# A change to a kernel

A Trainium2 kernel in raw Bass. Each change is traced through the code before it is run; then its result is given, and at the end why.

## The inputs

From the reference program:

~~~python
kernel_name = 'mk_seq_preln_d1_jaxref_r8_125019'
_drawn_inputs = setup_inputs
def setup_inputs(seed: int=0):
    np.random.seed(seed)
    _w = jnp.asarray
    def _L0_attn_setup():
        import jax, jax.numpy as jnp
        import numpy as np
        B, S, HID = (1, 256, 512)
        NH, NKV = (32, 8)
        HD = HID // NH
        GROUPS = NH // NKV
        ROPE_THETA = 10000.0
        def _rope_cos_sin(seq_len, head_dim, dtype=jnp.float32):
            inv_freq = 1.0 / ROPE_THETA ** (jnp.arange(0, head_dim, 2, dtype=jnp.float32) / head_dim)
            t = jnp.arange(seq_len, dtype=jnp.float32)
            freqs = jnp.outer(t, inv_freq)
            emb = jnp.concatenate([freqs, freqs], axis=-1)
            return (jnp.cos(emb).astype(dtype), jnp.sin(emb).astype(dtype))
        def _rotate_half(x):
            x1, x2 = jnp.split(x, 2, axis=-1)
            return jnp.concatenate([-x2, x1], axis=-1)
        def _apply_rope(x, cos, sin):
            return x * cos[None, None] + _rotate_half(x) * sin[None, None]
        key = jax.random.key(seed)
        k1, k2, k3, k4, k5 = jax.random.split(key, 5)
        return {'hidden_states': jax.random.normal(k1, (B, S, HID), jnp.float32), 'Wq': jax.random.normal(k2, (NH * HD, HID), jnp.float32) * 0.02, 'Wk': jax.random.normal(k3, (NKV * HD, HID), jnp.float32) * 0.02, 'Wv': jax.random.normal(k4, (NKV * HD, HID), jnp.float32) * 0.02, 'Wo': jax.random.normal(k5, (HID, NH * HD), jnp.float32) * 0.02}
    _L0_attn_in = _L0_attn_setup()
    def _L0_ffn_setup():
        import jax, jax.numpy as jnp
        import numpy as np
        HIDDEN = 512
        INTER = 1376
        key = jax.random.key(seed)
        k0, k1, k2, k3 = jax.random.split(key, 4)
        scale_h = 1.0 / np.sqrt(HIDDEN)
        scale_i = 1.0 / np.sqrt(INTER)
        return {'x': jax.random.normal(k0, (4, 32, HIDDEN), dtype=jnp.float32), 'w_gate': jax.random.normal(k1, (INTER, HIDDEN), dtype=jnp.float32) * scale_h, 'w_up': jax.random.normal(k2, (INTER, HIDDEN), dtype=jnp.float32) * scale_h, 'w_down': jax.random.normal(k3, (HIDDEN, INTER), dtype=jnp.float32) * scale_i}
    _L0_ffn_in = _L0_ffn_setup()
    _d = {'L0_attn_hidden_states': _L0_attn_in['hidden_states'], 'L0_attn_Wq': _L0_attn_in['Wq'], 'L0_attn_Wk': _L0_attn_in['Wk'], 'L0_attn_Wv': _L0_attn_in['Wv'], 'L0_attn_Wo': _L0_attn_in['Wo'], 'L0_ffn_w_gate': _L0_ffn_in['w_gate'], 'L0_ffn_w_up': _L0_ffn_in['w_up'], 'L0_ffn_w_down': _L0_ffn_in['w_down']}
    _x0 = _d['L0_attn_hidden_states']
    _d['L0_attn_hidden_states'] = jax.random.normal(jax.random.fold_in(jax.random.key(seed), 1), (2, 1024, 512), dtype=_x0.dtype)
    del _x0
    return _d
def setup_inputs(seed=0):
    import zlib
    import numpy as np
    out = dict(_drawn_inputs(seed))
    spreads = {}
    factors = {'L0_attn_Wq': 8.0, 'L0_attn_Wk': 8.0, 'L0_attn_Wv': 2.691, 'L0_attn_Wo': 2.788}
    for name, (base, spread) in spreads.items():
        noise = np.random.default_rng([zlib.crc32(name.encode()), seed]).standard_normal(out[name].shape)
        drawn = base * np.exp(spread * noise) if base else spread * noise
        out[name] = jnp.asarray(drawn.astype(out[name].dtype))
    for name, factor in factors.items():
        out[name] = (out[name] * factor).astype(out[name].dtype)
    return out
~~~

## The kernel

This version passes the check below. Parts that the changes do not touch are left out, as marked.

~~~python
from contextlib import ExitStack
import concourse.bass as bass
from concourse import mybir
ALU = mybir.AluOpType
ACT = mybir.ActivationFunctionType
F32 = mybir.dt.float32
F32R = mybir.dt.float32r
BF16 = mybir.dt.bfloat16
P = 128
HID = 512
KT = HID // P
BATCH, SEQ = 2, 1024
TOK = BATCH * SEQ
TT = TOK // P
ST = SEQ // P
NH, NKV = 32, 8
HD = HID // NH
GH = NH // NKV
QROWS, KROWS = NH * HD, NKV * HD
QK = QROWS + KROWS
QKV = QK + KROWS
QKT = QK // P
NG = BATCH * NKV
PARTS = 3
# ... lines 25 to 28 left out
CT = 4
CW = CT * P
EPS = 1e-5
SCALE = HD ** -0.5
NEG = -3.0e38
def wait(engine, sem, value):
    if not (isinstance(value, int) and value <= 0):
        engine.wait_ge(sem, value)
def wait_apart(engine, sem, value, passed):
    if not (isinstance(value, int) and value <= 0):
        engine.wait_ge(sem, value)
        if not isinstance(value, int):
            engine.sem_inc(passed, 1)
# ... lines 42 to 54 left out
def exists(t):
    return not isinstance(t, int) or 0 <= t < TT
def earlier(t, s):
    return t // 2 if isinstance(t, int) else (t - s) // 2
class Between:
    def __init__(self, nc, ctx):
        self.nc, self.ctx = nc, ctx
    def sb(self, name, shape, dt):
        return self.ctx.enter_context(self.nc.sbuf_tensor(name, shape, dt))
    def sem(self, name):
        return self.ctx.enter_context(self.nc.semaphore(name))
class ForB(Between):
    SLOTS = 3
    LOADS = PARTS * (PARTS + 1) + 1
    def __init__(self, nc, ctx):
        super().__init__(nc, ctx)
        self.v_all = self.sb("v_all", [P, NG, ST, 2 * HD], F32)
        self.parts = self.sb("parts", [P, PARTS, QKT, TOK], BF16)
        self.q_stack = [self.sb(f"q_stack{s}", [P, GH, SEQ], BF16) for s in range(self.SLOTS)]
        self.k_stack = [self.sb(f"k_stack{s}", [P, SEQ], BF16) for s in range(self.SLOTS)]
        self.mask = self.sb("mask", [P, SEQ], BF16)
        self.future = self.sb("future", [P, P], BF16)
        self.ident = self.sb("ident", [P, P], BF16)
        self.v_here = [self.sb(f"v_here{s}", [P, ST, 2 * HD], F32) for s in range(self.SLOTS)]
        self.parts_out = [self.sem(f"parts_out{b}") for b in range(BATCH)]
        self.stack_in = [self.sem(f"stack_in{s}") for s in range(self.SLOTS)]
    def constants(self, pool, ones_set, mask_set, ident_set):
# ... lines 82 to 86 left out
        pool.affine_select(out=self.mask[:, SEQ - P:], in_=self.mask[:, SEQ - P:], compare_op=ALU.is_ge, fill=NEG,
# ... lines 88 to 93 left out
    def load(self, sp, n, slot, q_parts, k_parts):
        done = self.stack_in[slot]
        rows = 0
        for m in range(PARTS):
            for r in range(PARTS - m):
                sp.dma_start(self.q_stack[slot][rows:rows + HD, :, :],
                             q_parts[m, bass.ds(n * GH * HD, GH * HD), :].rearrange("(h d) t -> d h t", d=HD)
                             ).then_inc(done, 16)
                sp.dma_start(self.k_stack[slot][rows:rows + HD, :], k_parts[r, bass.ds(n * HD, HD), :]).then_inc(done, 16)
                rows += HD
# ... lines 104 to 132 stand in the diff
        self.up_hi = self.sb("up_hi", [P, 2 * KT, INTER], F32R)
        self.up_lo = self.sb("up_lo", [P, 2 * KT, INTER], F32R)
# ... lines 135 to 141 stand in the diff
            return ctx.enter_context(nc.sbuf_tensor(name, shape, dt))
        def ps(name, shape):
# ... lines 144 to 150 stand in the diff
        sin = sb("a_sin", [P, TT, HD], F32)
        ident = sb("a_ident", [P, P], F32)
        x_in = sb("a_x_in", [P, 2, HID], F32)
# ... lines 154 to 158 left out
        xn = sb("a_xn", [P, 2, HID], F32)
        xn_hi = sb("a_xn_hi", [P, 2, HID], F32R)
        xn_lo = sb("a_xn_lo", [P, 2, HID], F32R)
# ... lines 162 to 165 left out
        xt_ps = ps("a_xt_ps", [P, 2, HID])
# ... lines 167 to 200 left out
        def store(engine, b):
            for done in (part0_done, part1_done, part2_done):
                engine.wait_ge(done, ST * (b + 1))
            for m in range(PARTS):
                at = bass.ds(b * SEQ, SEQ)
                engine.dma_start(q_parts[m, b * QROWS:(b + 1) * QROWS, :].rearrange("(c p) t -> p c t", p=P),
                                 parts[:, m, 0:QROWS // P, at]).then_inc(parts_out[b], 16)
                engine.dma_start(k_parts[m, b * KROWS:(b + 1) * KROWS, :],
                                 parts[:, m, QROWS // P, at]).then_inc(parts_out[b], 16)
        @block.sync
        def _(sp):
            sp.dma_start(x_in[:, 0, :], x[0:P, :]).then_inc(x_loaded[0], 16)
            sp.dma_start(x_in[:, 1, :], x[P:2 * P, :]).then_inc(x_loaded[1], 16)
            for k in range(KT):
                wait(sp, w_lo_ready, k - 1)
                sp.dma_start(w_raw[:, k % 2, :], wqkv_t[k * P:(k + 1) * P, :]).then_inc(weights_in[k % 2], 16)
            for b in range(BATCH):
                sp.dma_start(cos[:, b * ST:(b + 1) * ST, :], cos_t.rearrange("(t p) d -> p t d", p=P)).then_inc(tables_in, 16)
                sp.dma_start(sin[:, b * ST:(b + 1) * ST, :], sin_t.rearrange("(t p) d -> p t d", p=P)).then_inc(tables_in, 16)
            def load(t, s):
                sp.wait_ge(xn_done, t - 1)
                sp.dma_start(x_in[:, s, :], x[tok(t), :]).then_inc(x_loaded[s], 16)
# ... lines 223 to 231 left out
            sp.wait_ge(v_done, ST)
# ... lines 233 to 258 left out
        def _(act):
# ... lines 260 to 263 left out
            def hi(t, s):
                act.wait_ge(xt_done, t + 1)
                wait(act, qkv_done, t - 1)
                act.activation(xn_hi[:, s, :], xt_ps[:, s, :], ACT.Copy).then_inc(xn_hi_done, 1)
            def values(t, s):
                act.wait_ge(sin_done, 2 * t + 2)
                src = qkv_ps[:, s, QK:QKV].rearrange("p (g d) -> p g d", d=HD)
                act.activation(v_all[:, bass.ds(group_row(t), NKV), tile_of(t), 0:HD], src, ACT.Copy).then_inc(v_done, 1)
# ... lines 272 to 275 left out
            def first_parts(t, s):
                act.wait_ge(rt_done, t + 1)
                act.activation(parts[:, 0, :, tok(t)], rt_ps[:, 0:QK].rearrange("p (c t) -> p c t", c=QKT),
                               ACT.Copy).then_inc(part0_done, 1)
            def second_part(t, s):
                act.wait_ge(rest_done, t + 1)
                act.activation(parts[:, 1, :, tok(t)], rest[:, s, :].rearrange("p (c t) -> p c t", c=QKT),
                               ACT.Copy).then_inc(part1_done, 1)
            def step(t, s):
# ... lines 285 to 290 left out
                if isinstance(t, int) and t == -2:
                    for k in range(KT):
                        act.wait_ge(weights_in[k % 2], 16 * (k // 2 + 1))
                        act.activation(w_hi[:, k, :], w_raw[:, k % 2, :], ACT.Copy).then_inc(w_hi_ready, 1)
# ... lines 295 to 302 left out
        def _(dve):
# ... lines 304 to 314 left out
            def normalise(t, s):
                dve.wait_ge(std_done, t + 1)
                dve.reciprocal(rstd[:, s, :], std[:, s, :]).then_inc(rstd_done, 1)
                dve.wait_ge(rstd_done, t + 1)
                wait(dve, xt_done, t - 1)
                dve.tensor_scalar(xn[:, s, :], x_in[:, s, :], mean_var[:, s, 0:1], rstd[:, s, :],
                                  ALU.subtract, ALU.mult).then_inc(xn_done, 1)
# ... lines 322 to 325 left out
            def rotate(t, s):
# ... lines 327 to 330 left out
                dve.tensor_tensor(by_cos[:, s, :].rearrange("p (h d) -> p h d", d=HD), heads,
                                  cos[:, bass.ds(t, 1), :].to_broadcast([P, n, HD]),
                                  ALU.mult).then_inc(cos_done, 1)
                to = by_sin[:, s, :].rearrange("p (h d) -> p h d", d=HD)
                half = HD // 2
                for a, b in ((0, half), (half, 0)):
                    dve.tensor_tensor(to[:, :, a:a + half], heads[:, :, b:b + half],
                                      sin[:, bass.ds(t, 1), a:a + half].to_broadcast([P, n, half]),
                                      ALU.mult).then_inc(sin_done, 1)
# ... lines 340 to 367 left out
        def _(pe):
# ... lines 369 to 394 left out
            def step(t, s):
                if exists(t + 1):
                    x_transposes(t + 1, 1 - s)
                if exists(t - 2):
                    r_transposes(t - 2, s)
                if exists(t):
                    if isinstance(t, int) and t == 0:
                        pe.wait_ge(w_lo_ready, KT)
# ... lines 403 to 405 left out
def phase_b(nc, q_parts, k_parts, for_b, wo_t, for_c, o_vals, o_sums, recips):
    UNITS = GH * ST
    AHEAD = 6
    TURN = 2
    SLOTS, LOADS = for_b.SLOTS, for_b.LOADS
    HALF = SEQ // 2
    CHUNKS = [(hf, j) for hf in range(2) for j in range((hf + 1) * ST // 2)]
    NC = len(CHUNKS)
# ... lines 414 to 420 stand in the diff
            self.n, self.slot, self.turn = SLOTS * p + k, k % SLOTS, p + k // SLOTS
        def next(self, by=1):
            return At(self.p, self.k + by)
        def has(self, by=1):
            return not isinstance(self.n, int) or self.n + by < NG
    def start_of(c):
        hf, j = CHUNKS[c]
        q0 = max(hf * HALF, j * P)
        return q0, (hf + 1) * HALF - q0
    def unit_of(u):
        return ST - 1 - u // GH, u % GH
    def banks_of(u):
        wide = unit_of(u)[0] >= ST // 2
# ... lines 434 to 440 left out
    def plan():
        events = [("u", 1, u) for u in range(AHEAD, UNITS)]
        events += [("u", 2, u) for u in range(TURN)] + [("t", 1, 0)] + [("u", 2, u) for u in range(TURN, AHEAD)]
        cost = [P * (unit_of(u)[0] + 1) + 90 if kind == "u" else P for kind, _, u in events]
        work = [start_of(c)[1] + 100 for c in range(NC) for _ in range(GH)]
        out, e, done, made = [], 0, 0, 0
        for wk in work:
            made += wk
            here = []
            while e < len(events) and (done + cost[e] / 2) * sum(work) <= made * sum(cost):
                here.append(events[e])
                done += cost[e]
                e += 1
            out.append(here)
        out[-1] += events[e:]
# ... lines 456 to 461 stand in the diff
            for k in range(1, SLOTS + 1):
                step(At(p, k))
        for n in range(NG - 3, NG):
            step(At(n // SLOTS, n % SLOTS))
    with ExitStack() as ctx:
        def sb(name, shape, dt):
            return ctx.enter_context(nc.sbuf_tensor(name, shape, dt))
        def ps(name, shape, dt=F32):
            return ctx.enter_context(nc.psum_tensor(name, shape, dt))
        def sem(name):
            return ctx.enter_context(nc.semaphore(name))
# ... lines 473 to 480 stand in the diff
        maxima = sb("b_maxima", [P, SLOTS, UNITS], F32)
# ... lines 482 to 488 stand in the diff
        turn_ps = max_ps[0:PARTS * UNITS, 0:P // 2].bitcast(BF16)
        scores_max = sem("b_scores_max")
        max_read = sem("b_max_read")
        neg_done = sem("b_neg_done")
        turned = sem("b_turned")
        turn_copied = sem("b_turn_copied")
        neg_in = sem("b_neg_in")
        scores_exp = sem("b_scores_exp")
# ... lines 497 to 511 stand in the diff
        def _(sp):
            def neg_rows(g):
                sp.wait_ge(turn_copied, g.n + 1)
# ... lines 515 to 554 stand in the diff
                mx, rs, ng = maxima[:, g.slot, :], max_rest, neg_max
                base = SPLIT * g.n
                pool.wait_ge(max_read, UNITS * (g.n + 1))
                wait_apart(pool, turned, g.n, pool_passed)
                pool.tensor_scalar(ng[:, 0, :], mx, -1.0, None, ALU.mult).then_inc(neg_done, 1)
# ... lines 560 to 562 left out
                pool.tensor_scalar(ng[:, 1, :], rs[:, 0, :], -1.0, None, ALU.mult).then_inc(neg_done, 1)
                wait_apart(pool, neg_done, base + 3, pool_passed)
                pool.tensor_tensor(rs[:, 1, :], rs[:, 0, :], ng[:, 1, :], ALU.add).then_inc(neg_done, 1)
                wait_apart(pool, neg_done, base + 4, pool_passed)
                pool.tensor_scalar(ng[:, 2, :], rs[:, 1, :], -1.0, None, ALU.mult).then_inc(neg_done, 1)
            split(At(0, 0))
# ... lines 569 to 574 stand in the diff
        @block.scalar
        def _(act):
            def copy_turn(g):
                act.wait_ge(turned, g.n + 1)
                wait(act, neg_in, 16 * PARTS * g.n)
# ... lines 580 to 587 stand in the diff
                    for h in range(GH):
                        i = c * GH + h
                        act.wait_ge(scores_exp, GH * NC * g.n + i + 1)
                        if h == 0:
                            wait(act, pv_done, NC * g.n + c - PRING + 1)
                        if i == TURN_AT and g.has(1):
                            copy_turn(g.next(1))
                        act.activation(probs[:, c % PRING, h, 0:w], exp_ps[:, i % ERING, 0:w], ACT.Exp,
                                       scale=SCALE).then_inc(exp_done, 1)
                    if c == 1 and not (isinstance(g.n, int) and g.n == 0):
                        copy_o(g.next(-1), 1)
                    if c == ST // 2 + 1:
                        copy_o(g, 0)
            copy_turn(At(0, 0))
            over_groups(act, step)
            copy_o(At(0, NG - 1), 1)
        @block.vector
        def _(dve):
            def unit(g, u):
                i, h = unit_of(u)
                w = P * (i + 1)
                b0 = HALF * banks_of(u)[0]
                dve.wait_ge(scores_max, UNITS * g.n + u + 1)
                wait_apart(dve, max_read, UNITS * g.n + u - 3, dve_passed)
                dve.tensor_tensor_reduce(masked[:, u % 4, 0:w], max_ps[:, b0:b0 + w], mask[:, SEQ - w:], 1.0, NEG,
                                         ALU.add, ALU.max, maxima[:, g.slot, h * ST + i:h * ST + i + 1]).then_inc(max_read, 1)
            for u in range(UNITS):
                unit(At(0, 0), u)
# ... lines 616 to 625 stand in the diff
            over_groups(dve, step)
        @block.tensor
        def _(pe):
            def stacked(g):
                pe.wait_ge(stack_in[g.slot], 16 * LOADS * (g.turn + 1))
            def max_scores(g, u):
# ... lines 632 to 638 left out
                b0 = HALF * banks_of(u)[0]
                for k0 in range(0, w, HALF):
                    n = min(HALF, w - k0)
                    mm = pe.matmul(max_ps[:, b0 + k0:b0 + k0 + n], q_stack[g.slot][0:STACK, h, i * P:(i + 1) * P],
# ... lines 643 to 649 left out
            def exp_scores(g, c, h):
                hf, j = CHUNKS[c]
# ... lines 652 to 655 left out
                wait(pe, exp_done, GH * NC * g.n + i - ERING + 1)
# ... lines 657 to 661 left out
            def times_values(g, c):
                hf, j = CHUNKS[c]
                q0, w = start_of(c)
                pe.wait_ge(exp_done, GH * (NC * g.n + c + 1))
                if j == 0:
                    wait(pe, o_copied, 2 * g.n + hf)
# ... lines 668 to 696 left out
def split_weights(pool, pieces, loaded, hi_ready, lo_ready):
    def load(k):
        wait(pool, lo_ready, k - 1)
        pool.dma_start(pieces[k][1], pieces[k][0]).then_inc(loaded[k % 2], 16)
    load(0)
    for k, (_, raw, hi, lo) in enumerate(pieces):
        if k + 1 < len(pieces):
            load(k + 1)
        pool.wait_ge(loaded[k % 2], 16 * (k // 2 + 1))
# ... lines 706 to 708 left out
def phase_c(nc, x, o_vals, o_sums, recips, x1, xn_t, wgu_t, for_c, for_d):
    XRING = 4
    with ExitStack() as ctx:
        def sb(name, shape, dt):
            return ctx.enter_context(nc.sbuf_tensor(name, shape, dt))
        def ps(name, shape):
# ... lines 715 to 729 stand in the diff
        stats = sb("c_stats", [P, 2, 6], F32)
        mean_var = sb("c_mean_var", [P, 2, 2], F32)
        std = sb("c_std", [P, 2, 1], F32)
        rstd = sb("c_rstd", [P, 2, 1], F32)
        xn = sb("c_xn", [P, 2, HID], F32)
        xt_sb = sb("c_xt_sb", [P, 2, HID], F32)
        y_ps = ps("c_y_ps", [P, 2, HID])
        xt_ps = ps("c_xt_ps", [P, 2, HID])
        x_loaded = [sem(f"c_x_loaded{s}") for s in range(2)]
# ... lines 739 to 751 stand in the diff
        x1_done = sem("c_x1_done")
        stats_done = sem("c_stats_done")
        var_done = sem("c_var_done")
# ... lines 755 to 763 left out
        sp_passed = sem("c_sp_passed")
        block = ctx.enter_context(nc.Block())
        def tok(t):
            return bass.ds(t * P, P)
        def twice(s, t):
            return 16 * (t // 2 + 1) if isinstance(t, int) else 8 * (t - s) + 16
        def is_last(t, by=0):
# ... lines 771 to 783 stand in the diff
            def load_piece(t):
                q = piece(t)
                wait_apart(sp, up_lo_ready, t - 2, sp_passed)
                wait_apart(sp, up_loaded, 8 * t, sp_passed)
                sp.dma_start(flat(up_raw, q % 2), wgu_t[bass.ds(q * P, P), :]).then_inc(up_loaded, 16)
            def step(t, s):
                if exists(t + 2):
                    if not isinstance(t, int) or t >= 0:
                        load_o(t + 2, s)
# ... lines 793 to 804 stand in the diff
                    sp.dma_start(for_d.xn_raw[:, :, :], xn_t[:, 0:CW].rearrange("(k p) t -> p k t", p=P)).then_inc(xn_loaded, 16)
            over_tiles(sp, step)
            for s in range(2):
                sp.wait_ge(x1_stored[s], 8 * TT)
                sp.wait_ge(xt_stored[s], 8 * TT)
        @block.gpsimd
# ... lines 811 to 829 stand in the diff
        @block.scalar
# ... lines 831 to 839 stand in the diff
                act.activation(flat(up_hi, q), flat(up_raw, q % 2), ACT.Copy).then_inc(up_hi_ready, 2)
            def std_of(t, s):
                act.wait_ge(var_done, t + 1)
                wait(act, rstd_done, t - 1)
                act.activation(std[:, s, :], mean_var[:, s, 1:2], ACT.Sqrt, bias=eps[:, :]).then_inc(std_done, 1)
            def out(t, s):
                act.wait_ge(xt_done, t + 1)
                if isinstance(t, int):
# ... lines 848 to 850 left out
                act.activation(xt_sb[:, s, :], xt_ps[:, s, :], ACT.Copy).then_inc(xt_copied, 1)
# ... lines 852 to 854 left out
            def store_xt(t, s):
                act.wait_ge(xt_copied, t + 1)
                act.dma_start(xn_t[:, tok(t)].rearrange("(k p) t -> p k t", p=P),
                              xt_sb[:, s, :].rearrange("p (k t) -> p k t", k=KT)).then_inc(xt_stored[s], 16)
            def step(t, s):
                if exists(t + 1):
                    hi(t + 1, 1 - s)
                if exists(t - 2):
                    out(t - 2, s)
                if exists(t - 1):
                    std_of(t - 1, 1 - s)
                    store_x1(t - 1, 1 - s)
                if exists(t - 2):
                    store_xt(t - 2, s)
                if s == 0 and exists(t):
                    piece_hi(t)
                if is_last(t, 1):
                    act.wait_ge(xn_loaded, 16)
                    for k in range(KT):
                        act.activation(for_d.xn_hi[:, 0, k, :], for_d.xn_raw[:, k, :], ACT.Copy).then_inc(xn_hi_done, 1)
            over_tiles(act, step)
        @block.vector
        def _(dve):
# ... lines 878 to 884 stand in the diff
                dve.wait_ge(x_loaded[s], twice(s, t))
                if isinstance(t, int):
                    wait(dve, x1_stored[s], 16 * (t // 2))
# ... lines 888 to 898 left out
            def normalise(t, s):
                dve.wait_ge(std_done, t + 1)
                dve.reciprocal(rstd[:, s, :], std[:, s, :]).then_inc(rstd_done, 1)
                dve.wait_ge(rstd_done, t + 1)
                wait(dve, xt_done, t - 1)
                dve.tensor_scalar(xn[:, s, :], x1_sb[:, s, :], mean_var[:, s, 0:1], rstd[:, s, :],
                                  ALU.subtract, ALU.mult).then_inc(xn_done, 1)
            def step(t, s):
                if exists(t - 1):
                    residual(t - 1, 1 - s)
                    first_moments(t - 1, 1 - s)
                    moments(t - 1, 1 - s)
                if exists(t + 1):
                    lo(t + 1, 1 - s)
# ... lines 913 to 920 stand in the diff
                dve.tensor_tensor(for_d.xn_lo[:, 0, k, :], for_d.xn_raw[:, k, :], for_d.xn_hi[:, 0, k, :].bitcast(F32),
                                  ALU.subtract).then_inc(xn_lo_done, 1)
        @block.tensor
        def _(pe):
            def products(t, s):
                pe.wait_ge(attn_lo_done, t + 1)
                wait(pe, x1_done, t - 1)
                n = 0
                for k in range(KT):
                    for a, w in ((attn_hi, w_hi), (attn_hi, w_lo), (attn_lo, w_hi)):
                        mm = pe.matmul(y_ps[:, s, :], a[:, s, k, :], w[:, k, :], start=(n == 0), stop=(n == 3 * KT - 1))
# ... lines 932 to 939 left out
            def step(t, s):
                if exists(t - 2):
                    x_transposes(t - 2, s)
                if exists(t):
# ... lines 944 to 946 left out
def phase_d(nc, wd_t, x1, xn_t, out, for_d, from_c):
    NCH = TT // CT
    SPLIT_AT = 4
    def rows(i):
        return min(P, INTER - i * P)
    with ExitStack() as ctx:
        def sb(name, shape, dt):
            return ctx.enter_context(nc.sbuf_tensor(name, shape, dt))
        def ps(name, shape):
            return ctx.enter_context(nc.psum_tensor(name, shape, F32))
        def sem(name):
            return ctx.enter_context(nc.semaphore(name))
# ... lines 959 to 970 stand in the diff
        wd_loaded = [sem(f"d_wd_loaded{s}") for s in range(2)]
        wd_hi_ready = sem("d_wd_hi_ready")
        wd_lo_ready = sem("d_wd_lo_ready")
# ... lines 974 to 992 left out
        def is_first(c):
            return isinstance(c, int) and c == 0
        def has_next(c):
            return not isinstance(c, int) or c + 1 < NCH
        def slot(tensor, c, k):
# ... lines 998 to 1003 left out
        def _(sp):
            def load_xn(c):
                wait(sp, xn_lo_done, KT * (c - 1))
                sp.dma_start(xn_raw[:, :, :], xn_t[:, bass.ds(c * CW, CW)].rearrange("(k p) t -> p k t", p=P)).then_inc(xn_in, 16)
            def load_x1(c):
                wait(sp, out_stored, 16 * CT * c)
                sp.dma_start(y_sb[:, :, :], x1[bass.ds(c * CW, CW), :].rearrange("(a p) n -> p a n", p=P)).then_inc(x1_loaded, 16)
            def store(c):
                for a in range(CT):
                    sp.wait_ge(out_done, CT * c + a + 1)
                    sp.dma_start(out[bass.ds(c * CW + a * P, P), :], y_sb[:, a, :]).then_inc(out_stored, 16)
# ... lines 1015 to 1029 left out
        def _(act):
            def split_xn(c, k):
                act.wait_ge(xn_in, 16 * c)
                wait(act, u_done, IT * (c - 1))
                act.activation(slot(xn_hi, c, k), xn_raw[:, k, :], ACT.Copy).then_inc(xn_hi_done, 1)
            def silu(c, i):
# ... lines 1036 to 1039 left out
                act.activation(gate[0:r, i % 2, :], g_ps[0:r, i % 2, :], ACT.Silu).then_inc(gate_done, 1)
            def hi(c, i):
# ... lines 1042 to 1045 left out
                act.activation(h_hi[0:r, i % 2, :], prod[0:r, :], ACT.Copy).then_inc(h_hi_done, 1)
# ... lines 1047 to 1058 left out
        def _(dve):
            def split_xn(c, k):
                dve.wait_ge(xn_hi_done, KT * (c - 1) + k + 1)
# ... lines 1062 to 1064 left out
            def product(c, i):
# ... lines 1066 to 1070 left out
                dve.tensor_tensor(prod[0:r, :], u_ps[0:r, i % 2, :], gate[0:r, i % 2, :], ALU.mult).then_inc(prod_done, 1)
# ... lines 1072 to 1094 left out
        def _(pe):
            def up(c, i, w, bank, done):
                r = rows(i)
                n = 0
                for k in range(KT):
                    cols = slice(i * P, i * P + r)
                    if i == 0:
                        wait(pe, xn_lo_done, 0 if is_first(c) else KT * (c - 1) + k + 1)
# ... lines 1103 to 1105 left out
                mm.then_inc(done, 1)
# ... lines 1107 to 1119 left out
            def chunk(c):
                for i in range(IT):
# ... lines 1122 to 1126 left out
                    elif not is_first(c):
                        down(c - 1, IT - 1)
            over_chunks(pe, chunk)
            down(NCH - 1, IT - 1)
def transformer_layer(nc, x, wqkv_t, wo_t, wgu_t, wd_t, cos_t, sin_t, out):
    q_parts = nc.dram_tensor("q_parts", [PARTS, BATCH * QROWS, SEQ], BF16, kind="Internal").ap()
# ... lines 1133 to 1146 stand in the diff
        phase_d(nc, wd_t, x1, xn_t, out, for_d, for_c)
def kernel(L0_attn_hidden_states, L0_attn_Wq, L0_attn_Wk, L0_attn_Wv, L0_attn_Wo, L0_ffn_w_gate, L0_ffn_w_up,
           L0_ffn_w_down):
# ... lines 1150 to 1152 left out
    inv_freq = (1.0 / np.float32(10000.0) ** (np.arange(0, HD, 2, dtype=np.float32) / np.float32(HD))).astype(np.float32)
    angle = np.outer(np.arange(SEQ, dtype=np.float32), inv_freq).astype(np.float32)
    cos_t = np.concatenate([np.cos(angle), np.cos(angle)], axis=1).astype(np.float32)
    sin_t = np.concatenate([-np.sin(angle), np.sin(angle)], axis=1).astype(np.float32)
    def turned(w):
        return np.ascontiguousarray(np.asarray(w).T)
    arrays = {
        "x": np.ascontiguousarray(np.asarray(L0_attn_hidden_states).reshape(TOK, HID)),
        "wqkv_t": turned(np.concatenate([np.asarray(L0_attn_Wq), np.asarray(L0_attn_Wk), np.asarray(L0_attn_Wv)], axis=0)),
# ... lines 1162 to 1174 left out
~~~

## The check

Each version is built for the chip and then run in the instruction-level simulator with its race detector on. The run must end, and the outputs must be finite and agree with the reference within bounds. A version can fail by a data race, a semaphore race, a deadlock, NaN or inf, wrong values, a read of memory that it has not written, or a refusal by the build. The simulator fills memory that was never written with NaN and refuses most reads of bytes that still belong to an earlier tile. The race detector takes semaphore waits and drains, with what follows from them, as order. Queue order serves between TensorE's matmuls and transposes, except in the row-tile case below; on another engine it does not order a compute instruction's write after an earlier compute instruction's read, whatever the distance. It also counts as data races, when nothing orders them, two engines on one PSUM bank and 32-partition quadrant, reads included; two matmuls from different row tiles of one tiling mode into one bank and quadrant; and two Pool instructions in which different Q7 cores both read or both write the same 16 partitions, the cores being counted from each operand's start partition. A wait on an engine's compute instruction covers its earlier compute instructions. Most reads of SBUF or PSUM bytes last written under another tensor's name are refused, padding included.

## Change 1, to the kernel above

~~~diff
--- before.py
+++ after.py
@@ -104,29 +104,60 @@
         sp.dma_start(self.v_here[slot][:, :, :], self.v_all[:, bass.ds(n, 1), :, :].rearrange("p a j d -> p (a j) d")
                      ).then_inc(done, 16)
 class ForC(Between):
-    CHUNKS = 4
-    CHUNK = SEQ // CHUNKS
+    RING = 4
     def __init__(self, nc, ctx):
         super().__init__(nc, ctx)
         self.w_hi = self.sb("wo_hi", [P, KT, HID], F32R)
         self.w_lo = self.sb("wo_lo", [P, KT, HID], F32R)
-        self.o_in = self.sb("o_in", [P, 2, KT, P], F32)
-        self.r_in = self.sb("r_in", [P, 2, KT, P], F32)
+        self.o_in = self.sb("o_in", [P, self.RING, KT, P], F32)
+        self.o_last = self.sb("o_last", [P, SEQ], F32)
         self.o_loaded = [self.sem(f"o_loaded{s}") for s in range(2)]
-    def load(self, sp, o_vals, recips, t, s):
-        for dst, src in ((self.o_in, o_vals), (self.r_in, recips)):
-            rows = src.rearrange("g r t -> (g r) t")[bass.ds(t // ST * HID, HID), bass.ds(t % ST * P, P)]
-            sp.dma_start(dst[:, s, :, :], rows.rearrange("(k p) t -> p k t", p=P)).then_inc(self.o_loaded[s], 16)
-    def load_sums(self, sp, o_sums, b, sums, loaded):
-        o_sums = o_sums.rearrange("g h t -> (g h) t")
-        for c in range(self.CHUNKS):
-            sp.dma_start(sums[c * NH:(c + 1) * NH, :], o_sums[b * NH:(b + 1) * NH, c * self.CHUNK:(c + 1) * self.CHUNK]
-                         ).then_inc(loaded, 16)
-    def store_recips(self, sp, recips, b, inverted, stored):
-        rows = recips[b * NKV:(b + 1) * NKV, :, :].rearrange("g (h d) t -> (g h) d t", d=HD)
-        for c in range(self.CHUNKS):
-            sp.dma_start(rows[:, :, c * self.CHUNK:(c + 1) * self.CHUNK],
-                         inverted[c * NH:(c + 1) * NH, :].unsqueeze(1).to_broadcast([NH, HD, self.CHUNK])).then_inc(stored, 16)
+    def load(self, sp, o_vals, t, s):
+        rows = o_vals.rearrange("g r t -> (g r) t")[bass.ds(t // ST * HID, HID), bass.ds(t % ST * P, P)]
+        sp.dma_start(self.o_in[:, bass.ds(t % self.RING, 1), :, :].rearrange("p a k t -> p (a k) t"),
+                     rows.rearrange("(k p) t -> p k t", p=P)).then_inc(self.o_loaded[s], 16)
+class Sums:
+    COLS = GH * SEQ // P
+    def __init__(self, nc, ctx, phase, o_vals, o_sums, recips):
+        self.o_vals, self.o_sums, self.recips = o_vals, o_sums, recips
+        self.spread = ctx.enter_context(nc.sbuf_tensor(f"{phase}_sums", [P, self.COLS], F32))
+        self.inverted = ctx.enter_context(nc.sbuf_tensor(f"{phase}_inverted", [P, self.COLS], F32))
+        self.factors = ctx.enter_context(nc.sbuf_tensor(f"{phase}_factors", [P, SEQ], F32))
+        self.sums_out = ctx.enter_context(nc.semaphore(f"{phase}_sums_out"))
+        self.sums_in = ctx.enter_context(nc.semaphore(f"{phase}_sums_in"))
+        self.inverted_done = ctx.enter_context(nc.semaphore(f"{phase}_inverted_done"))
+        self.inverted_out = ctx.enter_context(nc.semaphore(f"{phase}_inverted_out"))
+        self.factors_in = ctx.enter_context(nc.semaphore(f"{phase}_factors_in"))
+        self.scaled = ctx.enter_context(nc.semaphore(f"{phase}_scaled"))
+        self.stored = ctx.enter_context(nc.semaphore(f"{phase}_o_stored"))
+    def group(self, dram, n):
+        return dram[bass.ds(n, 1), :, :]
+    def send(self, sp, o, n, done):
+        sp.dma_start(self.group(self.o_sums, n).rearrange("a h t -> (a h) t"), o[HD:P:2 * HD, :]).then_inc(self.sums_out, 16)
+        sp.wait_ge(self.sums_out, 16 * (done + 1))
+        sp.dma_start(self.spread[:, :], self.group(self.o_sums, n).rearrange("a h (c j) -> (a h c) j", j=self.COLS)
+                     ).then_inc(self.sums_in, 16)
+    def invert(self, dve, done):
+        dve.wait_ge(self.sums_in, 16 * (done + 1))
+        wait(dve, self.inverted_out, 16 * done)
+        dve.reciprocal(self.inverted[:, :], self.spread[:, :]).then_inc(self.inverted_done, 1)
+    def send_inverted(self, sp, n, done):
+        sp.wait_ge(self.inverted_done, done + 1)
+        sp.dma_start(self.group(self.recips, n).rearrange("a h (c j) -> (a h c) j", j=self.COLS), self.inverted[:, :]
+                     ).then_inc(self.inverted_out, 16)
+    def fetch_factors(self, sp, n, done):
+        sp.wait_ge(self.inverted_out, 16 * (done + 1))
+        for h in range(GH):
+            row = self.recips[bass.ds(n, 1), h:h + 1, :].rearrange("a h t -> (a h) t")
+            sp.dma_start(self.factors[h * 2 * HD:(h + 1) * 2 * HD, :], row.to_broadcast([2 * HD, SEQ])).then_inc(self.factors_in, 16)
+    def scale(self, pool, o, done):
+        pool.wait_ge(self.factors_in, 16 * GH * (done + 1))
+        pool.tensor_tensor(o, o, self.factors[:, :], ALU.mult).then_inc(self.scaled, 1)
+    def store(self, sp, o, n, done):
+        sp.wait_ge(self.scaled, done + 1)
+        for h in range(GH):
+            sp.dma_start(self.o_vals[bass.ds(n, 1), h * HD:(h + 1) * HD, :].rearrange("a p t -> (a p) t"),
+                         o[h * 2 * HD:(h * 2 + 1) * HD, :]).then_inc(self.stored, 16)
 class ForD(Between):
     def __init__(self, nc, ctx):
         super().__init__(nc, ctx)
@@ -135,7 +166,7 @@
         self.xn_raw = self.sb("ffn_xn_raw", [P, KT, CW], F32)
         self.xn_hi = self.sb("ffn_xn_hi", [P, 2, KT, CW], F32R)
         self.xn_lo = self.sb("ffn_xn_lo", [P, 2, KT, CW], F32R)
-def phase_a(nc, x, wqkv_t, cos_t, sin_t, q_parts, k_parts, for_b):
+def phase_a(nc, x, wqkv_t, cos_t, sin_t, q_parts, k_parts, for_b, for_c):
     v_all, parts, parts_out = for_b.v_all, for_b.parts, for_b.parts_out
     with ExitStack() as ctx:
         def sb(name, shape, dt):
@@ -144,7 +175,7 @@
             return ctx.enter_context(nc.psum_tensor(name, shape, F32))
         def sem(name):
             return ctx.enter_context(nc.semaphore(name))
-        w_raw = sb("a_w_raw", [P, 2, QKV], F32)
+        w_raw = for_c.o_in[:, :, :, :].rearrange("p (s a) k t -> p s (a k t)", s=2)[:, :, 0:QKV]
         w_hi = sb("a_w_hi", [P, KT, QKV], F32R)
         w_lo = sb("a_w_lo", [P, KT, QKV], F32R)
         cos = sb("a_cos", [P, TT, HD], F32)
@@ -414,7 +445,6 @@
     DIAG = [c for c, (hf, j) in enumerate(CHUNKS) if j * P >= hf * HALF]
     PRING = 4
     ERING = 3
-    STORES = GH + 1
     class At:
         def __init__(self, p, k):
             self.p, self.k = p, k
@@ -456,6 +486,10 @@
         return out
     PLAN = plan()
     TURN_AT = next(i for i, here in enumerate(PLAN) if ("t", 1, 0) in here)
+    def is_first(g):
+        return isinstance(g.n, int) and g.n == 0
+    def is_last(g):
+        return isinstance(g.n, int) and g.n == NG - 1
     def over_groups(engine, step):
         step(At(0, 0))
         with engine.Fori(0, (NG - 4) // SLOTS) as p:
@@ -473,8 +507,7 @@
         q_stack, k_stack, v_here = for_b.q_stack, for_b.k_stack, for_b.v_here
         mask, future, ident = for_b.mask, for_b.future, for_b.ident
         stack_in = for_b.stack_in
-        sums = sb("b_sums", [P, for_c.CHUNK], F32)
-        inverted = sb("b_inverted", [P, for_c.CHUNK], F32)
+        sums = Sums(nc, ctx, "b", o_vals, o_sums, recips)
         wo_raw = sb("b_wo_raw", [P, 2, HID], F32)
         probs = sb("b_probs", [P, PRING, GH, HALF], F32)
         masked = sb("b_masked", [P, 4, SEQ], BF16)
@@ -482,7 +515,7 @@
         max_rest = sb("b_max_rest", [P, 2, UNITS], F32)
         neg_max = sb("b_neg_max", [P, PARTS, UNITS], BF16)
         neg_max_t = sb("b_neg_max_t", [PARTS * UNITS, P], BF16)
-        o_sb = sb("b_o_sb", [P, 2, HALF], F32)
+        o_sb = [sb(f"b_o_sb{s}", [P, SEQ], F32) for s in range(SLOTS)]
         max_ps = ps("b_max_ps", [P, 2 * SEQ])
         exp_ps = ps("b_exp_ps", [P, ERING, HALF])
         o_ps = ps("b_o_ps", [P, HALF])
@@ -497,15 +530,12 @@
         exp_done = sem("b_exp_done")
         pv_done = sem("b_pv_done")
         o_copied = sem("b_o_copied")
-        sums_in = sem("b_sums_in")
-        inverted_done = sem("b_inverted_done")
-        recips_out = sem("b_recips_out")
         wo_loaded = [sem(f"b_wo_loaded{s}") for s in range(2)]
         wo_hi_ready = sem("b_wo_hi_ready")
         wo_lo_ready = sem("b_wo_lo_ready")
         dve_passed = sem("b_dve_passed")
         pool_passed = sem("b_pool_passed")
-        o_stored = [sem(f"b_o_stored{s}") for s in range(2)]
+        o_stored = sums.stored
         block = ctx.enter_context(nc.Block())
         SPLIT = 5
         @block.sync
@@ -515,40 +545,29 @@
                 for m in range(PARTS):
                     sp.dma_start(q_stack[g.slot][STACK + m:STACK + m + 1, :, :].rearrange("m h (i t) -> m (h i) t", t=P),
                                  neg_max_t[m * UNITS:(m + 1) * UNITS, :]).then_inc(neg_in, 16)
-            def store(g, hf):
-                sp.wait_ge(o_copied, 2 * g.n + hf + 1)
-                cols = slice(hf * HALF, (hf + 1) * HALF)
-                for h in range(GH):
-                    sp.dma_start(o_vals[bass.ds(g.n, 1), h * HD:(h + 1) * HD, cols].rearrange("a p t -> (a p) t"),
-                                 o_sb[h * 2 * HD:(h * 2 + 1) * HD, hf, :]
-                                 ).then_inc(o_stored[hf], 16)
-                sp.dma_start(o_sums[bass.ds(g.n, 1), :, cols].rearrange("a h t -> (a h) t"), o_sb[HD:P:2 * HD, hf, :]).then_inc(o_stored[hf], 16)
             def step(g):
-                if isinstance(g.n, int) and g.n == NG - 3:
-                    sp.wait_ge(o_stored[0], 16 * STORES * g.n)
-                    sp.wait_ge(o_stored[1], 16 * STORES * (g.n - 1))
-                    for_c.load_sums(sp, o_sums, 0, sums, sums_in)
-                if isinstance(g.n, int) and g.n == NG - 1:
-                    sp.wait_ge(inverted_done, 1)
-                    for_c.store_recips(sp, recips, 0, inverted, recips_out)
+                last = g.next(-1)
                 if g.has(2):
                     wait(sp, pv_done, NC * g.n)
                     g2 = g.next(2)
                     for_b.load(sp, g2.n, g2.slot, q_parts, k_parts)
-                if not (isinstance(g.n, int) and g.n == 0):
-                    store(g.next(-1), 1)
-                store(g, 0)
+                if not is_first(g):
+                    sp.wait_ge(o_copied, 2 * g.n)
+                    sums.send(sp, o_sb[last.slot], last.n, last.n)
+                    sums.send_inverted(sp, last.n, last.n)
+                    sums.fetch_factors(sp, last.n, last.n)
                 if g.has(1):
                     neg_rows(g.next(1))
+                if not is_first(g):
+                    sp.wait_ge(o_stored, 16 * GH * g.n)
+                    sums.store(sp, o_sb[last.slot], last.n, last.n)
+            sp.sem_inc(o_stored, 16 * GH)
             neg_rows(At(0, 0))
             sp.wait_ge(for_b.parts_out[1], 16 * 2 * PARTS)
             over_groups(sp, step)
-            sp.wait_ge(recips_out, 16 * for_c.CHUNKS)
+            sp.wait_ge(o_stored, 16 * GH * NG)
             for t in range(2):
-                for_c.load(sp, o_vals, recips, t, t)
-            store(At(0, NG - 1), 1)
-            sp.wait_ge(o_stored[0], 16 * STORES * NG)
-            sp.wait_ge(o_stored[1], 16 * STORES * NG)
+                for_c.load(sp, o_vals, t, t)
         @block.gpsimd
         def _(pool):
             def split(g):
@@ -569,6 +588,9 @@
             split_weights(pool, [(wo_t[k * P:(k + 1) * P, :], wo_raw[:, k % 2, :], for_c.w_hi[:, k, :], for_c.w_lo[:, k, :])
                                  for k in range(KT)], wo_loaded, wo_hi_ready, wo_lo_ready)
             def step(g):
+                if not is_first(g):
+                    last = g.next(-1)
+                    sums.scale(pool, o_sb[last.slot][:, :], last.n)
                 if g.has(1):
                     split(g.next(1))
             over_groups(pool, step)
@@ -580,8 +602,9 @@
                 act.activation(neg_max_t[:, :], turn_ps, ACT.Copy).then_inc(turn_copied, 1)
             def copy_o(g, hf):
                 act.wait_ge(pv_done, NC * g.n + (NC if hf else ST // 2))
-                wait(act, o_stored[hf], 16 * STORES * g.n)
-                act.activation(o_sb[:, hf, :], o_ps[:, :], ACT.Copy).then_inc(o_copied, 1)
+                wait(act, o_stored, 16 * GH * g.n)
+                o = for_c.o_last if is_last(g) else o_sb[g.slot]
+                act.activation(o[:, hf * HALF:(hf + 1) * HALF], o_ps[:, :], ACT.Copy).then_inc(o_copied, 1)
             def step(g):
                 for c in range(NC):
                     q0, w = start_of(c)
@@ -616,10 +639,9 @@
             for u in range(AHEAD):
                 unit(At(0, 1), u)
             def step(g):
-                if isinstance(g.n, int) and g.n == NG - 2:
-                    dve.wait_ge(sums_in, 16 * for_c.CHUNKS)
-                    dve.reciprocal(inverted[:, :], sums[:, :]).then_inc(inverted_done, 1)
-                for here in PLAN:
+                for i, here in enumerate(PLAN):
+                    if i == len(PLAN) // 3 and not is_first(g):
+                        sums.invert(dve, g.next(-1).n)
                     for kind, by, u in here:
                         if kind == "u" and g.has(by):
                             unit(g.next(by), u)
@@ -715,15 +737,13 @@
             return ctx.enter_context(nc.psum_tensor(name, shape, F32))
         def sem(name):
             return ctx.enter_context(nc.semaphore(name))
-        w_hi, w_lo, o_in, r_in, o_loaded = for_c.w_hi, for_c.w_lo, for_c.o_in, for_c.r_in, for_c.o_loaded
+        w_hi, w_lo, o_in, o_loaded, o_last = for_c.w_hi, for_c.w_lo, for_c.o_in, for_c.o_loaded, for_c.o_last
         up_hi, up_lo = for_d.up_hi, for_d.up_lo
         ident = sb("c_ident", [P, P], F32)
         eps = sb("c_eps", [P, 1], F32)
-        sums = sb("c_sums", [P, for_c.CHUNK], F32)
-        inverted = sb("c_inverted", [P, for_c.CHUNK], F32)
+        sums = Sums(nc, ctx, "c", o_vals, o_sums, recips)
         up_raw = sb("c_up_raw", [P, 2, INTER], F32)
         x_in = sb("c_x_in", [P, XRING, HID], F32)
-        attn = sb("c_attn", [P, 2, KT, P], F32)
         attn_hi = sb("c_attn_hi", [P, 2, KT, P], F32R)
         attn_lo = sb("c_attn_lo", [P, 2, KT, P], F32R)
         x1_sb = sb("c_x1_sb", [P, 2, HID], F32)
@@ -739,13 +759,9 @@
         x1_stored = [sem(f"c_x1_stored{s}") for s in range(2)]
         xt_stored = [sem(f"c_xt_stored{s}") for s in range(2)]
         pool_const = sem("c_pool_const")
-        sums_in = sem("c_sums_in")
-        inverted_done = sem("c_inverted_done")
-        recips_out = sem("c_recips_out")
         up_loaded = sem("c_up_loaded")
         up_hi_ready = sem("c_up_hi_ready")
         up_lo_ready = sem("c_up_lo_ready")
-        attn_done = sem("c_attn_done")
         attn_hi_done = sem("c_attn_hi_done")
         attn_lo_done = sem("c_attn_lo_done")
         y_done = sem("c_y_done")
@@ -771,13 +787,15 @@
             return isinstance(t, int) and t == TT - 1 + by
         def piece(t):
             return t // 2
+        def attn(t):
+            return o_in[:, bass.ds(t % for_c.RING, 1), :, :].rearrange("p a k t -> p (a k) t")
         def flat(tensor, i):
             return tensor[:, bass.ds(i, 1), :].rearrange("p a n -> p (a n)")
         @block.sync
         def _(sp):
             def load_o(t, s):
-                wait(sp, attn_done, t - 1)
-                for_c.load(sp, o_vals, recips, t, s)
+                wait(sp, attn_lo_done, t - for_c.RING + 1)
+                for_c.load(sp, o_vals, t, s)
             def load_x(t, s):
                 wait(sp, x1_done, t - XRING + 1)
                 sp.dma_start(flat(x_in, t % XRING), x[tok(t), :]).then_inc(x_loaded[s], 16)
@@ -793,12 +811,15 @@
                     load_x(t + 2, s)
                     if s == 0:
                         load_piece(t + 2)
-                if isinstance(t, int) and t == -2:
-                    for_c.load_sums(sp, o_sums, 1, sums, sums_in)
+                if isinstance(t, int) and t == -1:
+                    sums.send(sp, o_last, NG - 1, 0)
+                if isinstance(t, int) and t == 1:
+                    sums.send_inverted(sp, NG - 1, 0)
+                if isinstance(t, int) and t == 2:
+                    sums.fetch_factors(sp, NG - 1, 0)
                 if isinstance(t, int) and t == 3:
-                    sp.wait_ge(inverted_done, 1)
-                    for_c.store_recips(sp, recips, 1, inverted, recips_out)
-                    sp.wait_ge(recips_out, 16 * for_c.CHUNKS)
+                    sums.store(sp, o_last, NG - 1, 0)
+                    sp.wait_ge(sums.stored, 16 * GH)
                 if is_last(t):
                     for r in range(2):
                         sp.wait_ge(xt_stored[r], 8 * CT)
@@ -811,19 +832,14 @@
         def _(pool):
             identity(pool, pool_const, ident, 0)
             pool.memset(eps[:, :], EPS).then_inc(pool_const, 1)
-            def normalise_sums(t, s):
-                pool.wait_ge(o_loaded[s], 2 * twice(s, t))
-                wait(pool, attn_hi_done, t - 1)
-                wait(pool, attn_lo_done, t - 1)
-                pool.tensor_tensor(attn[:, s, :, :], o_in[:, s, :, :], r_in[:, s, :, :], ALU.mult).then_inc(attn_done, 1)
             def piece_lo(t):
                 q = piece(t)
                 pool.wait_ge(up_hi_ready, t + 2)
                 pool.tensor_tensor(flat(up_lo, q), flat(up_raw, q % 2), flat(up_hi, q).bitcast(F32),
                                    ALU.subtract).then_inc(up_lo_ready, 2)
             def step(t, s):
-                if exists(t + 2):
-                    normalise_sums(t + 2, s)
+                if isinstance(t, int) and t == 2:
+                    sums.scale(pool, o_last[:, :], 0)
                 if s == 1 and exists(t - 1):
                     piece_lo(t - 1)
             over_tiles(pool, step)
@@ -831,9 +847,9 @@
         def _(act):
             act.wait_ge(pool_const, 3)
             def hi(t, s):
-                act.wait_ge(attn_done, t + 1)
+                act.wait_ge(o_loaded[s], twice(s, t))
                 wait(act, y_done, t - 1)
-                act.activation(attn_hi[:, s, :, :], attn[:, s, :, :], ACT.Copy).then_inc(attn_hi_done, 1)
+                act.activation(attn_hi[:, s, :, :], attn(t), ACT.Copy).then_inc(attn_hi_done, 1)
             def piece_hi(t):
                 q = piece(t)
                 act.wait_ge(up_loaded, 8 * t + 16)
@@ -878,7 +894,7 @@
             def lo(t, s):
                 dve.wait_ge(attn_hi_done, t + 1)
                 wait(dve, y_done, t - 1)
-                dve.tensor_tensor(attn_lo[:, s, :, :], attn[:, s, :, :], attn_hi[:, s, :, :].bitcast(F32),
+                dve.tensor_tensor(attn_lo[:, s, :, :], attn(t), attn_hi[:, s, :, :].bitcast(F32),
                                   ALU.subtract).then_inc(attn_lo_done, 1)
             def residual(t, s):
                 dve.wait_ge(y_done, t + 1)
@@ -913,8 +929,7 @@
                 if exists(t - 1):
                     normalise(t - 1, 1 - s)
                 if isinstance(t, int) and t == 0:
-                    dve.wait_ge(sums_in, 16 * for_c.CHUNKS)
-                    dve.reciprocal(inverted[:, :], sums[:, :]).then_inc(inverted_done, 1)
+                    sums.invert(dve, 0)
             over_tiles(dve, step)
             for k in range(KT):
                 dve.wait_ge(xn_hi_done, k + 1)
@@ -959,12 +974,12 @@
         up_hi, up_lo = for_d.up_hi, for_d.up_lo
         xn_raw, xn_hi, xn_lo = for_d.xn_raw, for_d.xn_hi, for_d.xn_lo
         h_hi, h_lo = from_c.w_hi, from_c.w_lo
-        gate = from_c.o_in[:, :, :, :].rearrange("p s a t -> p s (a t)")
-        wd_raw = from_c.r_in[:, :, :, :].rearrange("p s a t -> p s (a t)")
+        gate = from_c.o_in[:, 0:2, :, :].rearrange("p s k t -> p s (k t)")
+        wd_raw = from_c.o_in[:, 2:4, :, :].rearrange("p s k t -> p s (k t)")
+        prod = from_c.o_last[:, 0:CW]
         wd_hi = sb("d_wd_hi", [P, IT, HID], F32R)
         wd_lo = sb("d_wd_lo", [P, IT, HID], F32R)
         y_sb = sb("d_y_sb", [P, CT, HID], F32)
-        prod = sb("d_prod", [P, CW], F32)
         g_ps = ps("d_g_ps", [P, 2, CW])
         u_ps = ps("d_u_ps", [P, 2, CW])
         y_ps = ps("d_y_ps", [P, CT, HID])
@@ -1133,14 +1148,14 @@
     k_parts = nc.dram_tensor("k_parts", [PARTS, BATCH * KROWS, SEQ], BF16, kind="Internal").ap()
     o_vals = nc.dram_tensor("o_vals", [NG, GH * HD, SEQ], F32, kind="Internal").ap()
     o_sums = nc.dram_tensor("o_sums", [NG, GH, SEQ], F32, kind="Internal").ap()
-    recips = nc.dram_tensor("recips", [NG, GH * HD, SEQ], F32, kind="Internal").ap()
+    recips = nc.dram_tensor("recips", [NG, GH, SEQ], F32, kind="Internal").ap()
     x1 = nc.dram_tensor("x1", [TOK, HID], F32, kind="Internal").ap()
     xn_t = nc.dram_tensor("xn_t", [HID, TOK], F32, kind="Internal").ap()
     with ExitStack() as until_d:
         for_c = ForC(nc, until_d)
         with ExitStack() as until_b:
             for_b = ForB(nc, until_b)
-            phase_a(nc, x, wqkv_t, cos_t, sin_t, q_parts, k_parts, for_b)
+            phase_a(nc, x, wqkv_t, cos_t, sin_t, q_parts, k_parts, for_b, for_c)
             phase_b(nc, q_parts, k_parts, for_b, wo_t, for_c, o_vals, o_sums, recips)
         for_d = ForD(nc, until_d)
         phase_c(nc, x, o_vals, o_sums, recips, x1, xn_t, wgu_t, for_c, for_d)
~~~

### Trace

1. The diff, in order.
- ForC: `o_in` becomes [P,4,4,128], `o_last` [P,1024] is new, `r_in` goes, and `load` is one DMA. Class `Sums` brings spread, inverted, factors and seven semaphores.
- phase_a: `w_raw` becomes a view of `o_in`.
- phase_b: per-group normalisation, three `o_sb` slots, one `o_stored` semaphore with a starting `sem_inc`; SP, Pool, ACT and DVE steps change.
- phase_c: group 15 is scaled through `o_last`; `attn` becomes a ring-of-4 view of `o_in`.
- phase_d: gate and wd_raw are views of two slots of `o_in` each, and prod becomes a view of `o_last`. `recips` becomes [NG,GH,SEQ].

2. Shapes. HD=16, GH=4, NG=16, COLS=4·1024/128=32. `o[HD:P:2*HD, :]` names partitions 16, 48, 80, 112, which is [4,1024], equal to one group of o_sums. "(a h c) j" gives 4·32=128 rows of 32, and strides 1024 and 32 merge. Factors: four rows broadcast to 32 partitions each, covering 128. Store takes rows 32h to 32h+16. `w_raw` is 2×1024 cut to QKV=768. `attn(t)` is [P,4,128], the same as `attn_hi[:, s]`. These agree.

3. Space, phase b, bytes per partition. ForB: 16384+61440+24576+6144+2048+512+3072=114176. ForC: 8192·3+4096=28672. Own: 4352 (Sums) + 4096 + 32768 + 8192 + 384 + 256 + 192 + 256 + 12288 = 62784. The total is 205632. The Trainium skill's SBUF page leaves about 208 KiB after the descriptor scratch. It fits.

4. Space, phase d: up_hi and up_lo 88064, xn 40960, ForC 28672, wd 2·22528=45056, y_sb 8192; total 210944. It leaves about 1,900 bytes, with `prod` no longer separate. Phase c: 157696 shared plus about 44.7 thousand, near 202400. Both fit on the printed tensors.

5. Does the group chain order its buffers in phase b? SP step g handles n=g-1. It waits `o_copied` ≥ 2g, which is both halves. `send` waits for its first DMA before rereading o_sums. Spread is next overwritten in step g+1, after `send_inverted` waited for `inverted_done`. `inverted` is rewritten after `wait(dve, self.inverted_out, 16 * done)`. recips is read after `inverted_out` 16(n+1). Factors are rewritten in step g+1, after `store` waited `scaled` ≥ n+1. Each of these semaphores has only one group in flight. `factors_in` has four DMAs, awaited together at 64(n+1).

6. Pool multiplies `o` in place while the sums DMA reads it? SP waited `sums_out` before issuing the chain that ends in `factors_in`, so the read is finished. Both operands are SBUF F32, legal for Pool.

7. `o_stored`, with its start of 64. Step g=1: SP waits 64, issues 4 stores, value 128. Step 2 waits 128. Step 15 waits 960 and ends at 1024=16·GH·NG, the final wait. ACT `copy_o(g)` waits 64g, i.e. stores to g-2. Slot reuse by g needs store g-3, so the wait is stricter than needed. Can store g-1's increments meet it early? They are issued only after SP itself saw 64g. The DMA page asks for a dedicated semaphore that is 0 at first DMA use; here it is 64. No printed builder check refuses this, and the arithmetic counts the full multiples, but a residual doubt stays.

8. Slots: the loop has k=1..3, so `next(-1)` has k=0..2. Tail n=15 is At(5,0); next(-1) has k=-1, slot 2, n=14, matching 14%3. Group 15 goes to `o_last` in both halves, since the final `At(0, NG - 1)` also satisfies `is_last`. The first symbolic trip waits `inverted_out` ≥ 0, trivially true.

9. Deadlock? PLAN has 48 entries; invert stands at i=16. It needs SP's send, hence ACT's `copy_o(g-1, 1)` after c=1, i.e. exponentials 0..7. PE needs only max units planned up to about there, which DVE serves before i=16. Pool scales g-1, then splits g+1. The turn event follows 26 units of by=1 and two of by=2, so it falls after index 16. ACT's `copy_o(g, 0)` at c=5 needs store g-2, at the end of SP step g-1; that needs neg_rows(g), whose copy_turn was in ACT step g-1. At g=15 the loop still reaches i=16 with no units. No cycle appears.

10. Phase c, group 15. SP t=-1 sends; DVE at t=0 inverts; SP t=1 sends the inverse, t=2 fetches, Pool t=2 scales, SP t=3 stores and waits 64. Are t=1 and t=2 plain ints? `over_tiles` is left out, but existing special cases at 0 and at 3 with steps in order place both in the prologue. load_o(8) is first issued at t=6, after the store. SP at t=2 runs load_piece(4) before the fetch: it needs `up_lo_ready` ≥ 2, given by Pool t=1. Pool is not yet in its t=2 wait, so there is no cycle. Loads of tiles below 8 touch groups 0..7 only.

11. Ring of `o_in`. load_o(t+2) waits `attn_lo_done` ≥ t-1, so tile t-2, the same slot, is read by DVE, and ACT's earlier read is covered by `attn_hi_done`. `o_loaded` is now 16 per tile, matching `twice(s, t)`. WAR is closed.

12. But may load t and load t+2 be in flight together on `o_loaded[s]`? The new wait says only that tile t-2 is consumed. The DMA page warns that two DMAs sharing one semaphore may fill each other's count. The wait for tile t could in principle be met by mixed engine increments. The surviving `load_x` has this structure on SP's side: `x1_done` ≥ t-1, two semaphores over a ring of 4, same SP queue, 128 partitions, and no printed SP wait covers x(t). That version is stated to pass with the detector on. This is evidence about how the checker treats such pairs, not proof of safety on silicon; the suspicion stays open as the main risk.

13. Names. `w_raw` and `gate`/`wd_raw` lie in tensor `o_in`, and `prod` in `o_last`, each under one name. All of an `o_in` slot is overwritten by a load before phase c reads it. `o_last` has both halves written by ACT in phase b, before phase c's send. Its last reader, the store, is awaited at t=3 before phase d writes prod.

14. Phase c `hi(t)` waits `y_done` for attn_hi and `o_loaded` for its input; removed `attn_done` has no remaining waiter. Removed `sums_in`, `recips_out` and `inverted_done` have none either.

15. Weighing: every buffer hand-over found has a closing wait. The riskiest new access is the `o_in` load two tiles ahead; its overwrite is closed by `wait(sp, attn_lo_done, t - for_c.RING + 1)`, while its semaphore sharing would surface as a semaphore race if the checker objected. The preset `o_stored` is second. The forecast is a pass, with the semaphore race as the alternative.

Verdict before the run: it passes the check (chance of passing: 72 in 100).

### Result

The version failed with a semaphore race.

~~~text
SemaphoreRace: SP (I-6592) increments semaphore 100:o_loaded0 from 16 to 32 and is not ordered after Activation (I-6786)'s wait for it >= 16, which can be met by SP (I-1531) (incremented it to 16) and also by this update: on hardware the wait may pass after either.
~~~

## Trying a fix

Step 12 found it. SP (I-6592) is tile 2's load, raising `o_loaded0` from 16 to 32; Activation (I-6786) is `hi(0)`; SP (I-1531) is tile 0's load. `load_o` must first await the slot's earlier load. `load_x` has no such wait either and gets the same one.

~~~diff
--- before.py
+++ after.py
@@ -795,7 +795,9 @@
         def _(sp):
             def load_o(t, s):
+                wait_apart(sp, o_loaded[s], twice(s, t - 2), sp_passed)
                 wait(sp, attn_lo_done, t - for_c.RING + 1)
                 for_c.load(sp, o_vals, t, s)
             def load_x(t, s):
+                wait_apart(sp, x_loaded[s], twice(s, t - 2), sp_passed)
                 wait(sp, x1_done, t - XRING + 1)
                 sp.dma_start(flat(x_in, t % XRING), x[tok(t), :]).then_inc(x_loaded[s], 16)
~~~

Each load now follows SP's own wait for every earlier increment of its semaphore, so the next increment is ordered after those that the consumer's wait counts. For tile 2 the value is 16; for `load_x` of tiles 0 and 1 it is 0 and skipped. The waits depend only on DMAs already issued, so they add no cycle. No memory is added. The main risk is a second fault in phase c or d that this race hid. Chance of passing: 77 in 100.

The patched version passed the check.

The passing run confirms that the added waits leave no race that the check reports; the patched version was not run on a chip. The `o_loaded` wait cures the fault. What it awaits is the previous load on the same semaphore, tile t-2's, not the previous load of the same ring slot as the try's text says; that one is tile t-4's. Tile t's load is no longer in flight with tile t-2's, while the loads of neighbouring tiles may still overlap and the ring of four stays. The `load_x` wait was not tested alone, and the check accepted that code without it.

## Why change 1 failed

The rule is that an increment which a wait did not count is safe when it is ordered after that wait, or after the increments that the wait counted. The DMA page of the Trainium skill gives the reason: a DMA's engines finish independently, so a later DMA on the same semaphore can fill an earlier one's count.

Before the change `wait(sp, attn_done, t - 1)` protected these lines, because Pool's `normalise_sums` had already waited on `o_loaded[s]` for tile t-2.

That page reports stale data from this in one test program on trn2. ACT could therefore read part of a tile before it landed. That harm on a chip is possible, not run here.

The trace in hindsight. Step 12 found the hazard and then let it go. It set the acceptance of `load_x` against its own argument. That assumed one passing pair licenses another. That the checker accepts `load_x` proved nothing about `o_loaded`.

The diff itself decided the matter: the removed `attn_done` wait with t - 1 covered tile t-2, and the new one, evaluated for tile 2, is 2-4+1 = -1, so `wait` emits nothing. Step 14 checked that removed `attn_done` "has no remaining waiter", not what its wait had ordered. Step 11 closed only the overwrite of the slot, which is right but a different question. Step 15 named the correct alternative and ranked it below a pass.

The second doubt, the preset `sp.sem_inc(o_stored, 16 * GH)`, is untouched in the patched version, which passed with it. The space sum of 205632 in step 3 recounts correctly.

To carry over. When a deeper buffer ring loosens a load's wait but the completion semaphores stay at two, check separately that the next load on a semaphore is ordered after the consumer's wait for the previous one, or after the increments which that wait counts; evaluate the new wait for the first tile that reuses the semaphore.
